# A change to a kernel

A Trainium2 kernel in raw Bass. Each change is traced through the code before it is run; then its result is given, and at the end why.

## The inputs

From the reference program:

~~~python
kernel_name = 'mk_xattn_ffn_d2_seqx_r8_cf6c20'
~~~

The reference program's inputs, by name, type and shape:

~~~text
x: float32 [2, 512, 128]
ctx_1024: float32 [2, 77, 128]
L0_xattn_Wqkv: float32 [384, 128]
L0_xattn_Wout: float32 [128, 128]
L0_xattn_b_out: float32 [128]
L0_xattn_Wgate: float32 [128, 128]
L0_xattn_b_gate: float32 [128]
L0_xattn_gamma: float32 [128]
L0_xattn_beta: float32 [128]
L0_ffn_Wg: float32 [128, 8]
L0_ffn_bg: float32 [8]
L0_ffn_W1: float32 [8, 128, 512]
L0_ffn_b1: float32 [8, 512]
L0_ffn_W2: float32 [8, 512, 128]
L0_ffn_b2: float32 [8, 128]
L1_xattn_W_Q: float32 [128, 128]
L1_xattn_b_Q: float32 [128]
L1_xattn_W_K: float32 [128, 128]
L1_xattn_b_K: float32 [128]
L1_xattn_W_V: float32 [128, 128]
L1_xattn_b_V: float32 [128]
L1_xattn_W_O: float32 [128, 128]
L1_xattn_b_O: float32 [128]
L1_ffn_router_w: float32 [8, 128]
L1_ffn_w1: float32 [8, 128, 512]
L1_ffn_w2: float32 [8, 512, 128]
~~~

## The kernel

This version passes the check below. Parts that the changes do not touch are left out, as marked.

~~~python
import numpy as np
import concourse.bass as bass
from concourse import mybir
from contextlib import ExitStack
B, T, D = 2, 512, 128
KV = 77
H, DH = 16, 8
P = 128
TILES = B * T // P
TB = T // P
KP = KV + 1
Q4 = 4
BN = 128
NEAR = P * BN // T + 2
LOW = 64
ST = 3 * H // Q4 * DH
GT = 2
GROUPS = TILES // GT
GQ = GT * P
UG = H // Q4
UNITS = UG * GROUPS
AHEAD = 2
RING = 4
E, K2 = 8, 2
FF = 512
FC = FF // P
SLOT = 384
SC = SLOT // P
PIECE = 2
PIECES = E // PIECE
RAWS = 3
NSLOT = E * SLOT
NPAIR = B * T * K2
ROW = D + 1
CAP_D = int(1.25 * B * T * K2 / E) + 1
EPS = 1e-5
SCALE = DH ** -0.5
GATE_DIV = float(np.float32(1.0) / np.float32(1.0 + 1e-6))
WARM_START = 11
WARM_SUM = 12
WARM_TAIL = [0, 0]
WARM_ROWS = [3, 3]
C_COS, C_SIN, C_MASK = 0, T, 2 * T
C_IOTA = C_MASK + Q4
C_PAIR = C_IOTA + E
C_BROW = C_PAIR + TILES * K2
C_BCOL = C_BROW + TB * KP
C_END = C_BCOL + TB * P
R_BOUT, R_BGATE, R_BO, R_BV, R_BG, R_B2 = 0, D, 2 * D, 3 * D, 4 * D, 4 * D + E
R_END = R_B2 + E * D
V_GAMMA, V_BETA, V_BOUT, V_BQ, V_BK, V_B1 = 0, 1, 2, 3, 4, 5
V_END = V_B1 + E * FC
W_FIRST = 5
W_NAMES = ["q0", "q0p", "k0", "k0p", "v0", "out0", "gate0", "q1", "k1", "v1", "o1"]
PE_STEPS = [dict(project=4, turn=8, logits=9, ranks=10, next_context=8, next_parts=10, next_keys=11,
                 turn3=6, logits3=8, ranks3=9),
            dict(project=4, turn=7, logits=7, ranks=9)]
DVE_STEPS = [dict(attended=5, projected3=6, residual3=6, hidden3=8, projected=7, residual=7, hidden=9,
                  choose=11, slots=12, next_context=12, next_parts=13, next_keys=14, choose3=10, slots3=11),
             dict(attended=5, residual=7, hidden=8, choose=10, slots=11)]
ACT_STEPS = [dict(tanh3=4, tanh=5, copies=8, turned=8),
             dict(copies=9, turned=7, kept3=6)]
POOL_STEPS = [dict(deviation=9, residual=12, send=14),
              dict(deviation=5, residual=7, send=10)]
PE_QUERIES = [[(-1, "tokens", 0), (-1, "tokens", 1), (-1, "queries", 0), (-1, "keys", 0), (-1, "stack", 0),
# ... lines 66 to 70 left out
ACT_QUERIES = [[(-1, "tokens", 0), (-1, "values", 0), (-1, "tokens", 1), (-1, "high", 0), (-1, "keys", 0),
# ... lines 72 to 76 left out
DVE_QUERIES = [[(-1, "keys", 0), (-1, "stack", 0), (-1, "rotated", 1), (0, "second", 1), (1, "stack", 1),
# ... lines 78 to 82 left out
GATE_TURN = 6
WEIGHT_TURNS = [[6, 7, 8, 9], [3, 4, 5, 6]]
def at_turn(queries, turn):
    return [(name, g) for when, name, g in queries if when == turn]
def due(steps, u):
    for name, delay in steps.items():
        g, rest = divmod(u - delay - (UG - 1), UG)
        if name[-1] == "3":
            if u == UNITS - 1 + delay:
                yield name[:-1], GROUPS - 1
        elif rest == 0 and 0 <= g < GROUPS and not (g == GROUPS - 1 and name + "3" in steps):
            yield name, g
# ... lines 95 to 98 left out
    def weights(out):
        inv = BN / out
        at = (np.arange(out) + 0.5) * inv - 0.5
        w = np.maximum(0.0, 1.0 - np.abs(at[None, :] - np.arange(BN)[:, None]) / max(inv, 1.0))
        return w / w.sum(axis=0, keepdims=True)
# ... lines 104 to 128 left out
def two_block_kernel(nc, x, ctx, consts, sq, cols, rows, wg, wr, wo, w1b, w2b, w1d, w2d, out):
    F32, BF16, U32 = mybir.dt.float32, mybir.dt.bfloat16, mybir.dt.uint32
    F32R = mybir.dt.float32r
    ALU = mybir.AluOpType
    ACT = mybir.ActivationFunctionType
    AX = mybir.AxisListType
    with ExitStack() as stack:
        def sb(name, shape, dt=F32):
            return stack.enter_context(nc.sbuf_tensor(name, shape, dt))
        def sem(name):
            return stack.enter_context(nc.semaphore(name))
        sent = [nc.dram_tensor(f"sent{m}", (NSLOT, ROW), F32, kind="Internal").ap() for m in range(2)]
        back = [nc.dram_tensor(f"back{m}", (NPAIR, D), F32, kind="Internal").ap() for m in range(2)]
# ... lines 142 to 145 left out
        router = sb("router", [P, 2, E])
# ... lines 147 to 155 left out
        hidk = sb("hidk", [P, TILES, K2, ROW])
# ... lines 157 to 168 left out
        inT = sb("inT", [P, B, T])
# ... lines 170 to 212 left out
        xhi = sb("xhi", [P, 2, SLOT], F32R)
        xlo = sb("xlo", [P, 2, SLOT], F32R)
        hT = sb("hT", [P, 2, FC, SLOT])
        outer = attT[:, 1, P:2 * P]
        gatef = xe[0:1, 0, 0, 0:D]
        gater = qhi[0:LOW + 1, 0, :]
        gateo = qlo[0:LOW + 1, 0, 0:D]
        ye = probT[:].rearrange("p g h q -> p (g h q)")[:, 0:E * SC * D].rearrange("p (e c d) -> p e c d", e=E, c=SC)
        got = xe[:].rearrange("p e c d -> p (e c d)")[:, 0:TILES * K2 * D]\
            .rearrange("p (t k d) -> p t k d", t=TILES, k=K2)
        raw = hT[:].rearrange("p a f s -> p (a f s)").rearrange("p (n e f) -> p n e f", e=PIECE, f=FF)
        most = sb("most", [P, 1])
        mostu = sb("mostu", [P, 1], U32)
        wover = sb("wover", [P, TILES, E])
        overh = hT[:].rearrange("p a f s -> p (a f s)")[:, 0:FC * T].rearrange("p (f t) -> p f t", f=FC)
        ps = stack.enter_context(nc.psum_tensor("ps", [P, 8, 512], F32))
        BS, BK, BND, BMX, BY, BR = 0, 2, 4, 5, 6, 7
        STACK_BANKS = [[BS, BY, BY, BY], [BS, BK, BY, BY]]
        def tokens_bank(g):
            return (BR, BND)[g % 2]
        def queries_bank(a, g):
            return (BY, BMX, BY, BND if a else BR)[g]
        def weight(name):
            return sqw[:, W_NAMES.index(name), :]
        s_ctx = sem("ctx_loaded")
        s_x = [sem(f"x_loaded{b}") for b in range(B)]
        s_sq = sem("square_weights_loaded")
        s_cst = sem("constants_loaded")
        s_cstb = sem("bias_factors_loaded")
        s_h = sem("first_norm")
        s_rows = sem("row_loads")
        s_blank = [sem(f"blank_rows{m}") for m in range(2)]
        s_w2 = [sem(f"second_weights{m}") for m in range(2)]
        s_w1 = [sem(f"first_weights_piece{k}") for k in range(PIECES)]
        s_w1hi = [sem(f"first_weights_high{m}") for m in range(2)]
        s_w1lo = [sem(f"first_weights_low{m}") for m in range(2)]
        s_xhi = [sem(f"expert_rows_high{m}") for m in range(2)]
        s_set = sem("constants_set")
        s_iset = sem("ident_steps")
        s_dve = sem("dve_order")
# ... lines 253 to 276 left out
        s_sc = [sem(f"scores{m}") for m in range(2)]
        s_peak = [sem(f"maxima{m}") for m in range(2)]
        s_pkT = [sem(f"maxima_transposed{m}") for m in range(2)]
        s_pkTsb = [sem(f"maxima_in_stack{m}") for m in range(2)]
# ... lines 281 to 298 left out
        s_hTp = [sem(f"moe_input_T{m}") for m in range(2)]
        s_hTsb = [sem(f"moe_input_T_sbuf{m}") for m in range(2)]
# ... lines 301 to 303 left out
        s_pick = [sem(f"picked{m}") for m in range(2)]
        s_rank = [sem(f"ranks{m}") for m in range(2)]
        s_slot = [sem(f"slots{m}") for m in range(2)]
# ... lines 307 to 324 left out
        CAP = [SLOT, CAP_D]
        EVEN = [c + c % 2 for c in CAP]
        def place(u):
            g, j = divmod(u, UG)
            return g // (GROUPS // B), GQ * g, j
        def stacked(a, g, i):
            return (qst[0:ST, 2 * i:2 * i + 2, GQ * g:GQ * g + GQ],
                    ps[0:ST, STACK_BANKS[a][g] + i, :].rearrange("p (j t) -> p j t", j=2))
        def chunk_rows(cap, c):
            return min(P, cap - P * c)
        def overflows(eng):
            eng.wait_ge(s_most, 1)
            return eng.If(eng.value_load(mostu[0:1, 0:1], min_val=0, max_val=B * T) > SLOT)
        block = stack.enter_context(nc.Block())
        @block.sync
        def _(sp):
# ... lines 341 to 346 left out
            sp.dma_start(row[:], rows.broadcast_to([P, R_END])).then_inc(s_rows, 16)
            sp.dma_start(router[:, 0, :], wg).then_inc(s_rows, 16)
            sp.dma_start(router[:, 1, :], wr).then_inc(s_rows, 16)
            sp.dma_start(outer, wo).then_inc(s_rows, 16)
            def blanks(m):
                for e in range(E):
                    sp.dma_start(sent[m][e * SLOT:(e + 1) * SLOT, :].rearrange("(c p) d -> p c d", p=P),
                                 blank[:]).then_inc(s_blank[m], 16)
                for n in range(TILES):
                    sp.dma_start(back[m][n * GQ:(n + 1) * GQ, :].rearrange("(c p) d -> p c d", p=P),
                                 blank[:, 0:K2, 0:D]).then_inc(s_blank[m], 16)
            def first_weights(m, k):
                if k >= RAWS:
                    sp.wait_ge(s_w1lo[m], k - RAWS + 1)
                w = (w1b, w1d)[m].rearrange("p (n e f) -> p n e f", e=PIECE, f=FF)
                sp.dma_start(raw[:, k % RAWS], w[:, k]).then_inc(s_w1[k], 16)
# ... lines 363 to 399 left out
        def _(pool):
# ... lines 401 to 417 left out
            def link(ins):
                step[0] += 1
                ins.then_inc(s_pool, 1)
                pool.wait_ge(s_pool, step[0])
            count = [0]
            def deviations(var, parts=P):
                count[0] += 1
                pool.wait_ge(s_var, count[0])
                link(pool.tensor_scalar_add(vare[0:parts, var], mv[0:parts, var, 1], EPS))
                pool.tensor_tensor(rstd[0:parts, var], vare[0:parts, var], power[0:parts, var],
                                   ALU.pow).then_inc(s_rstd, 1)
            def of_batch(b):
                return slice(TB * b, TB * b + TB)
            def of_group(g):
                return slice(GT * g, GT * g + GT)
            def send(m, g):
                pool.wait_ge(s_slot[m], g + 1)
                pool.wait_ge(s_hidk[m], g + 1)
                if g == 0:
                    pool.wait_ge(s_blank[m], 16 * (E + TILES))
                for t in range(GT * g, GT * g + GT):
                    for k in range(K2):
                        pool.indirect_dma_start(
                            sent[m], bass.IndirectOffsetOnAxis(ap=slotu[:, t, k:k + 1], axis=0),
                            hidk[:, t, k, :], None, bounds_check=NSLOT - 1, oob_is_err=False).then_inc(s_sent[m], 16)
            def residual(g):
                pool.wait_ge(s_hid[1], g + 1)
                if g == GROUPS - 1:
                    pool.wait_ge(s_kept, 1)
                pool.tensor_tensor(base[:, of_group(g), :], xres[:, of_group(g), :], hidk[:, of_group(g), 0, 0:D],
                                   ALU.add).then_inc(s_base, 1)
            def low_weights(m, k):
                pool.wait_ge(s_w1hi[m], k + 1)
                for e in range(PIECE):
                    for half in (slice(0, FF // 2), slice(FF // 2, FF)):
                        w = w1lo[:, PIECE * k + e, half]
                        part = pool.tensor_tensor(w, raw[:, k % RAWS, e, half],
                                                  w1hi[:, PIECE * k + e, half].bitcast(F32), ALU.subtract)
                        if e < PIECE - 1 or half.start == 0:
                            link(part)
                part.then_inc(s_w1lo[m], 1)
            def route(m):
                for u in range(UNITS + max(POOL_STEPS[m].values())):
                    if u in WEIGHT_TURNS[m]:
                        low_weights(m, WEIGHT_TURNS[m].index(u))
                    for name, g in due(POOL_STEPS[m], u):
                        if name == "deviation":
                            deviations(of_group(g))
                        elif name == "residual":
                            if m == 1:
                                residual(g)
                        else:
                            send(m, g)
# ... lines 471 to 484 left out
            def rotary_sum(g):
                pool.wait_ge(s_rope, g + 1)
                q = q32[:, g % 2, :]
                pool.tensor_tensor(q, q, ropeb[:, g % 2, :], ALU.add).then_inc(s_qsum, 1)
            def low_queries(g):
                pool.wait_ge(s_qhi, g + 1)
                if g >= 2:
                    pool.wait_ge(s_qrep, g - 1)
                pool.tensor_tensor(qlo[:, g % 2, :], q32[:, g % 2, :], qhi[:, g % 2, :].bitcast(F32), ALU.subtract)\
                    .then_inc(s_qlo, 1)
# ... lines 495 to 535 left out
        def _(act):
# ... lines 537 to 545 left out
            act.wait_ge(s_cstb, 16)
            act.copy(btok[:], cst[:, C_BCOL:C_BCOL + TB * P].rearrange("p (t k) -> p t k", t=TB))
            act.copy(bkey[:], cst[:, C_BROW:C_BROW + TB * KP].rearrange("p (t k) -> p t k", t=TB)).then_inc(s_bfac, 1)
            def high_weights(m, k):
                act.wait_ge(s_w1[k], 16 * (m + 1))
                act.copy(w1hi[:, PIECE * k:PIECE * k + PIECE, :], raw[:, k % RAWS]).then_inc(s_w1hi[m], 1)
            def load_table(func, n):
                act.activation(spare[0:1, n:n + 1], one[0:1, 0:1], func)
            def maxima(a, u):
                b, at, j = place(u)
                act.wait_ge(s_pkT[a], u + 1)
                act.copy(qst[ST:ST + Q4, j, at:at + GQ], ps[0:Q4, BMX, GQ * (u % 2):GQ * (u % 2) + GQ])\
                   .then_inc(s_pkTsb[a], 1)
            def attention(a, u):
                if u == 0:
                    maxima(a, 0)
                g, rest = divmod(u - AHEAD - 1, UG)
                if rest == UG - 1 and 0 <= g < GROUPS:
                    act.wait_ge(s_pv[a], UG * (g + 1))
                    if g >= 1:
                        act.wait_ge(s_att[a], g)
                    act.copy(numden, ps[:, BND, :].rearrange("p (i t) -> p i t", i=2)).then_inc(s_nd[a], 1)
                if u < UNITS:
                    act.wait_ge(s_st[a], u + 1)
                    if u >= RING:
                        act.wait_ge(s_pv[a], u - RING + 1)
                    act.activation(probT[0:KV, u % RING].rearrange("p (i q) t -> p i (q t)", i=2),
                                   ps[0:KV, BK:BK + 2, :], ACT.Exp).then_inc(s_exp[a], 1)
                if u + 1 < UNITS:
                    maxima(a, u + 1)
            def tanh(a, g):
                act.wait_ge(s_yz, g + 1)
                act.activation(norm[:, GT * g:GT * g + GT, :], ps[:, BY, :].rearrange("p (t n d) -> p t n d", t=GT, n=2)[:, :, 1],
                               ACT.Tanh, scale=0.5).then_inc(s_tanh, 1)
            def copies(m, g):
                act.wait_ge(s_hid[m], g + 1)
                s = slice(GT * g, GT * g + GT)
                act.copy(hidk[:, s, 1, 0:D], hidk[:, s, 0, 0:D]).then_inc(s_hidk[m], 1)
            def turned(m, g):
                act.wait_ge(s_hTp[m], g + 1)
                b, at = divmod(g, GROUPS // B)
                act.copy(inT[:, b, GQ * at:GQ * at + GQ], ps[:, BR, 0:GQ]).then_inc(s_hTsb[m], 1)
            def weights(m):
                act.wait_ge(s_dif[m], GROUPS)
                act.activation(wexp[:], wdif[:], ACT.Exp).then_inc(s_wexp[m], 1)
            def kept(m, g):
                act.wait_ge(s_var, 1 + 2 * B + 3 * GROUPS)
                act.copy(xres[:, GT * g:GT * g + GT, :], ps[:, BY, 0:GQ].rearrange("p (t d) -> p t d", t=GT))\
                   .then_inc(s_kept, 1)
            steps = dict(tanh=tanh, copies=copies, turned=turned, kept=kept)
            def experts(m):
                act.wait_ge(s_w1lo[m], PIECES)
                for e in range(E):
                    for f in range(FC):
                        n = FC * e + f
                        act.wait_ge(s_up[m], n + 1)
                        if e >= 2:
                            act.wait_ge(s_down[m], SC * (e - 1))
                        bias = col[:, V_B1 + n:V_B1 + n + 1] if m == 0 else 0.0
                        act.activation(hT[:, e % 2, f, 0:CAP[m]], ps[:, 2 + n % 4, 0:CAP[m]], ACT.Silu,
                                       bias=bias).then_inc(s_silu[m], 1)
            def keys_out(a):
                act.wait_ge(s_krep, a + 1)
                rep = ps[0:ST, BND:BND + 2, :].rearrange("p i (j c) -> p (i j) c", j=2)
                act.copy(krep[:], rep[:, :, 0:B * KP]).then_inc(s_krepsb, 1)
            def values_out():
                act.wait_ge(s_kv, 1)
                for b in range(B):
                    v = ps[0:KV, 3, b * D:(b + 1) * D].rearrange("p (g j d) -> p g j d", g=4, j=4)
                    for j in range(4):
                        last = act.copy(vpad[:, b, j:H:4, DH * j:DH * j + DH], v[:, :, j, :])
                last.then_inc(s_kvfree, 1)
            def attention_input(a, g):
                act.wait_ge(s_inTp, GROUPS * a + g + 1)
                b, at = divmod(g, GROUPS // B)
                dst = inT[:, b, GQ * at:GQ * at + GQ]
                if a == 0:
                    act.activation(dst, ps[:, tokens_bank(g), 0:GQ], ACT.Identity, scale=col[:, V_GAMMA:V_GAMMA + 1],
                                   bias=col[:, V_BETA:V_BETA + 1]).then_inc(s_inT, 1)
                else:
                    act.copy(dst, ps[:, tokens_bank(g), 0:GQ]).then_inc(s_inT, 1)
            def high_queries(a, g):
                if g >= 2:
                    act.wait_ge(s_qrep, GROUPS * a + g - 1)
                if a == 0:
                    act.wait_ge(s_qsum, g + 1)
                    act.copy(qhi[:, g % 2, :], q32[:, g % 2, :]).then_inc(s_qhi, 1)
                else:
                    act.wait_ge(s_q, GROUPS + g + 1)
                    act.activation(qhi[:, g % 2, :], ps[:, queries_bank(a, g), 0:GQ], ACT.Identity,
                                   bias=col[:, V_BQ:V_BQ + 1]).then_inc(s_qhi, 1)
            def stack_half(a, g):
                act.wait_ge(s_qrep, GROUPS * a + g + 1)
                act.copy(*stacked(a, g, 0)).then_inc(s_qstA, 1)
            def query_steps(a, turn):
                for name, g in at_turn(ACT_QUERIES[a], turn):
                    if name == "tokens":
                        attention_input(a, g)
                    elif name == "high":
                        high_queries(a, g)
                    elif name == "stack":
                        stack_half(a, g)
                    elif name == "values":
                        values_out()
                    elif a == 0:
                        keys_out(0)
# ... lines 652 to 683 left out
        def _(dve):
            order = {s_dve: 0, s_oorder: 0}
            def link(ins, on=s_dve):
                order[on] += 1
                ins.then_inc(on, 1)
                dve.wait_ge(on, order[on])
            def variances(src, n, at, parts=P):
                for k in range(n):
                    last = dve.bn_stats(stats[0:parts, at + k, :], src[:, k, :])
                link(last)
                for k in range(n):
                    last = dve.bn_aggr(mv[0:parts, at + k, :], stats[0:parts, at + k, :])
                last.then_inc(s_var, 1)
            group = [0]
            def normed(dst, src, n, at, parts=P):
                group[0] += 1
                dve.wait_ge(s_rstd, group[0])
                for k in range(n):
                    last = dve.tensor_scalar(dst[:, k, :], src[:, k, :], mv[0:parts, at + k, 0:1],
                                             rstd[0:parts, at + k:at + k + 1], ALU.subtract, ALU.mult)
                return last
            def attention(a, u):
                if u < UNITS:
                    dve.wait_ge(s_sc[a], u + 1)
                    s = ps[:, BS:BS + 2, 0:Q4 * KP].rearrange("p i (q k) -> p i q k", q=Q4)[:, :, :, 0:KV]
                    dve.tensor_reduce(peak[:, u % 2], s, AX.X, ALU.max, negate=True).then_inc(s_peak[a], 1)
            def rows_of(g):
                return slice(GT * g, GT * g + GT)
            def attended(a, g):
                dve.wait_ge(s_nd[a], g + 1)
                b, at = divmod(g, GROUPS // B)
                link(dve.reciprocal(rden, numden[:, 1]))
                dve.tensor_tensor(attT[:, b, GQ * at:GQ * at + GQ], numden[:, 0], rden, ALU.mult)\
                   .then_inc(s_att[a], 1)
            def projected(a, g):
                if g == GROUPS - 1:
                    return
                dve.wait_ge(s_tanh, g + 1)
                if g == 0:
                    dve.wait_ge(s_hbase, 2 * B)
                dve.tensor_tensor(ytok[:, rows_of(g), :], ps[:, BY, :].rearrange("p (t n d) -> p t n d", t=GT, n=2)[:, :, 0],
                                  hidb[:, rows_of(g), :], ALU.add).then_inc(s_yread, 1)
            def residual(a, g):
                s = rows_of(g)
                if a == 0:
                    dve.wait_ge(s_tanh, g + 1)
                    if g < GROUPS - 1:
                        dve.wait_ge(s_yread, g + 1)
                        link(dve.scalar_tensor_tensor(out=ytok[:, s, :], in0=norm[:, s, :], scalar=1.0, in1=ytok[:, s, :],
                                                      op0=ALU.add, op1=ALU.mult))
                    else:
                        y = ps[:, BY, :].rearrange("p (t n d) -> p t n d", t=GT, n=2)[:, :, 0]
                        dve.scalar_tensor_tensor(out=ytok[:, s, :], in0=norm[:, s, :], scalar=1.0, in1=y,
                                                 op0=ALU.add, op1=ALU.mult).then_inc(s_yread, 1)
                        dve.wait_ge(s_yread, GROUPS)
                    link(dve.scalar_tensor_tensor(out=xres[:, s, :], in0=ytok[:, s, :], scalar=0.5, in1=base[:, s, :],
                                                  op0=ALU.mult, op1=ALU.add))
                elif g == GROUPS - 1:
                    dve.wait_ge(s_yz, 2 * GROUPS)
                    variances(ps[:, BY, 0:GQ].rearrange("p (t d) -> p t d", t=GT), GT, GT * g)
                    return
                else:
                    dve.wait_ge(s_yz, GROUPS + g + 1)
                    bo = row[:, R_BO:R_BO + D].unsqueeze(1).broadcast_to([P, GT, D])
                    dve.tensor_tensor(ytok[:, s, :], ps[:, BY, 0:GQ].rearrange("p (t d) -> p t d", t=GT), bo, ALU.add)\
                       .then_inc(s_yread, 1)
                    dve.wait_ge(s_yread, GROUPS + g + 1)
                    link(dve.tensor_tensor(xres[:, s, :], xres[:, s, :], ytok[:, s, :], ALU.add))
                variances(xres[:, s, :], GT, GT * g)
            def hidden(m, g):
                if m == 1 and g == 0:
                    dve.wait_ge(s_sent[0], 16 * NPAIR // P)
                src = xres[:, rows_of(g), :]
                if m == 1 and g == GROUPS - 1:
                    dve.wait_ge(s_kept, 1)
                    src = ps[:, BY, 0:GQ].rearrange("p (t d) -> p t d", t=GT)
                normed(hidk[:, rows_of(g), 0, 0:D], src, GT, GT * g).then_inc(s_hid[m], 1)
            def choose(m, g):
                s = rows_of(g)
                dve.wait_ge(s_log[m], g + 1)
                lp = ps[:, BR, 0:GT * E].rearrange("p (t e) -> p t e", t=GT)
                if m == 0:
                    bg = gbias[:].unsqueeze(1).broadcast_to([P, GT, E])
                    link(dve.scalar_tensor_tensor(out=logit[:, s, :], in0=lp, scalar=GATE_DIV, in1=bg,
                                                  op0=ALU.mult, op1=ALU.add))
                else:
                    link(dve.tensor_copy(logit[:, s, :], lp))
                for t in range(GT * g, GT * g + GT):
                    last = dve.max(top[:, t, :], logit[:, t, :])
                link(last)
                for t in range(GT * g, GT * g + GT):
                    last = dve.max_index(topi[:, t, :], top[:, t, :], logit[:, t, :])
                order[s_dve] += 1
                last.then_inc(s_dve, 1)
                dve.tensor_tensor(wdif[:, s], top[:, s, 1], top[:, s, 0], ALU.subtract).then_inc(s_dif[m], 1)
                dve.wait_ge(s_dve, order[s_dve])
                link(dve.tensor_copy(topf[:, s, :], topi[:, s, 0:K2]))
                iota = cst[:, C_IOTA:C_IOTA + E].unsqueeze(1).unsqueeze(1).broadcast_to([P, GT, K2, E])
                link(dve.tensor_tensor(pick[:, s], topf[:, s, :].unsqueeze(3).broadcast_to([P, GT, K2, E]), iota,
                                       ALU.is_equal))
                dve.tensor_tensor(picked[:, s, :], pick[:, s, 0, :], pick[:, s, 1, :], ALU.add).then_inc(s_pick[m], 1)
            def chosen_so_far(m, g):
                t = GT * g
                dve.wait_ge(s_pick[m], g + 1)
                if g == 0:
                    dve.tensor_tensor(chosen[:, 1, :], picked[:, t, :], picked[:, t + 1, :], ALU.add)\
                       .then_inc(s_chosen[m], 1)
                else:
                    link(dve.tensor_tensor(chosen[:, g + 1, :], chosen[:, g, :], picked[:, t, :], ALU.add))
                    dve.tensor_tensor(chosen[:, g + 1, :], chosen[:, g + 1, :], picked[:, t + 1, :], ALU.add)\
                       .then_inc(s_chosen[m], 1)
            def slots(m, g):
                s = rows_of(g)
                if g < GROUPS - 1:
                    chosen_so_far(m, g)
                dve.wait_ge(s_rank[m], g + 1)
                rp = ps[:, BR, P:P + GT * E].rearrange("p (t e) -> p t e", t=GT)
                link(dve.tensor_tensor(ranked[:, s], pick[:, s], rp.unsqueeze(2).broadcast_to([P, GT, K2, E]), ALU.mult))
                link(dve.tensor_reduce(rank[:, s, :], ranked[:, s], AX.X, ALU.add))
                dve.tensor_scalar(over[:, s, :], rank[:, s, :], float(CAP[m]), float(NSLOT), ALU.is_ge, ALU.mult)
                link(dve.scalar_tensor_tensor(out=slot[:, s, :], in0=topf[:, s, :], scalar=float(SLOT),
                                              in1=rank[:, s, :], op0=ALU.mult, op1=ALU.add))
                dve.tensor_tensor(slotu[:, s, :], slot[:, s, :], over[:, s, :], ALU.add).then_inc(s_slot[m], 1)
                if m == 0 and g == GROUPS - 1:
                    link(dve.tensor_reduce(most[:], ps[:, BR, 2 * P:2 * P + E], AX.X, ALU.max))
                    dve.tensor_copy(mostu[:], most[:]).then_inc(s_most, 1)
            def keys_and_values(a):
                dve.wait_ge(s_kv, a + 1)
                kp = ps[:, 2, 0:B * KV].rearrange("p (b k) -> p b k", b=B)
                k = kT[:, :, 0:KV]
                if a == 0:
                    kr = ps[:, 2, 256:256 + B * KV].rearrange("p (b k) -> p b k", b=B)
                    cos = cst[:, C_COS:C_COS + KV].unsqueeze(1).broadcast_to([P, B, KV])
                    sin = cst[:, C_SIN:C_SIN + KV].unsqueeze(1).broadcast_to([P, B, KV])
                    link(dve.memset(kT[:, :, KV:KP], 0.0))
                    link(dve.scalar_tensor_tensor(out=k, in0=kp, scalar=SCALE, in1=cos, op0=ALU.mult, op1=ALU.mult))
                    link(dve.scalar_tensor_tensor(out=ropek[:], in0=kr, scalar=SCALE, in1=sin, op0=ALU.mult, op1=ALU.mult))
                    link(dve.tensor_tensor(k, k, ropek[:], ALU.add))
                else:
                    link(dve.tensor_scalar(k, kp, col[:, V_BK:V_BK + 1], SCALE, ALU.add, ALU.mult))
                link(dve.tensor_copy(khi[:], kT[:]))
                dve.tensor_tensor(klo[:], kT[:], khi[:].bitcast(F32), ALU.subtract).then_inc(s_ksplit, 1)
                for b in range(B if a == 1 else 0):
                    v = ps[0:KV, 3, b * D:(b + 1) * D].rearrange("p (g j d) -> p g j d", g=4, j=4)
                    for j in range(4):
                        dst = vpad[:, b, j:H:4, DH * j:DH * j + DH]
                        bv = row[0:KV, R_BV:R_BV + D].rearrange("p (g j d) -> p g j d", g=4, j=4)
                        last = dve.tensor_tensor(dst, v[:, :, j, :], bv[:, :, j, :], ALU.add)
                if a == 1:
                    last.then_inc(s_kvfree, 1)
            def stack_keys(a, b):
                dve.wait_ge(s_krepsb, a + 1)
                own = cst[0:ST, C_MASK:C_MASK + Q4].unsqueeze(1).unsqueeze(3).broadcast_to([ST, UG, Q4, KP])
                dve.tensor_tensor(kst[0:ST, b].rearrange("p (j q) k -> p j q k", j=UG),
                                  krep[:, :, b * KP:(b + 1) * KP].unsqueeze(2).broadcast_to([ST, UG, Q4, KP]), own,
                                  ALU.mult).then_inc(s_kvsb, 1)
            def next_context(m, g):
                if g == GROUPS - 1:
                    dve.wait_ge(s_ctxT, 2)
                    dve.tensor_copy(kinT[:], ps[:, BS, 0:B * KV].rearrange("p (b k) -> p b k", b=B)).then_inc(s_kin, 1)
            def next_parts(m, g):
                if g == GROUPS - 1:
                    keys_and_values(1)
            def next_keys(m, g):
                if g == GROUPS - 1:
                    for b in range(B):
                        stack_keys(1, b)
# ... lines 851 to 853 left out
            def queries(a, g):
                at = GQ * (g % (GROUPS // B))
                dve.wait_ge(s_q, g + 1)
                if g >= 2:
                    dve.wait_ge(s_qlo, g - 1)
                dve.tensor_tensor(q32[:, g % 2, :], ps[:, queries_bank(a, g), 0:GQ], cst[:, C_COS + at:C_COS + at + GQ], ALU.mult)
                dve.tensor_tensor(ropeb[:, g % 2, :], ps[:, queries_bank(a, g), GQ:2 * GQ], cst[:, C_SIN + at:C_SIN + at + GQ],
                                  ALU.mult).then_inc(s_rope, 1)
            def low_queries(a, g):
                dve.wait_ge(s_qhi, GROUPS + g + 1)
                if g >= 2:
                    dve.wait_ge(s_qrep, GROUPS + g - 1)
                dve.scalar_tensor_tensor(out=qlo[:, g % 2, :], in0=ps[:, queries_bank(a, g), 0:GQ], scalar=col[:, V_BQ:V_BQ + 1],
                                         in1=qhi[:, g % 2, :].bitcast(F32), op0=ALU.add, op1=ALU.subtract)\
                   .then_inc(s_qlo, 1)
            def first_queries():
                q = q32[:, 0, :]
                dve.wait_ge(s_rope, 1)
                dve.tensor_tensor(q, q, ropeb[:, 0, :], ALU.add).then_inc(s_qsum, 1)
                dve.wait_ge(s_qhi, 1)
                dve.tensor_tensor(qlo[:, 0, :], q, qhi[:, 0, :].bitcast(F32), ALU.subtract).then_inc(s_qlo, 1)
            def second_norm(b):
                s = slice(TB * b, TB * b + TB)
                normed(norm[:, s, :], hid[:, s, :], TB, TB * b).then_inc(s_norm, 1)
            def stack_half(a, g):
                dve.wait_ge(s_qrep, GROUPS * a + g + 1)
                dve.tensor_copy(*stacked(a, g, 1)).then_inc(s_qstD, 1)
            def experts(m):
                def rows(e):
                    dve.wait_ge(s_xT[m], e + 1)
                    if e >= 2:
                        dve.wait_ge(s_up[m], FC * (e - 1))
                    x = ps[:, e % 2, 0:EVEN[m]]
                    dve.tensor_copy(xhi[:, e % 2, 0:EVEN[m]], x).then_inc(s_xhi[m], 1)
                    dve.wait_ge(s_xhi[m], e + 1)
                    dve.tensor_tensor(xlo[:, e % 2, 0:EVEN[m]], x, xhi[:, e % 2, 0:EVEN[m]].bitcast(F32), ALU.subtract)\
                       .then_inc(s_xTsb[m], 1)
# ... lines 891 to 903 left out
                def weights():
                    dve.wait_ge(s_wexp[m], 1)
                    link(dve.tensor_scalar(wden[:], wexp[:], 1.0, None, ALU.add))
                    link(dve.reciprocal(wtok[:, :, 0], wden[:]))
                    link(dve.tensor_tensor(wtok[:, :, 1], wexp[:], wtok[:, :, 0], ALU.mult))
# ... lines 909 to 928 left out
            def before_attention(g):
                combine(0, g)
                dve.wait_ge(s_sum[0], GT * (g + 1))
                variances(xres[:, rows_of(g), :], GT, GT * g)
            def attention_norm(g):
                normed(norm[:, rows_of(g), :], xres[:, rows_of(g), :], GT, GT * g).then_inc(s_norm, 1)
# ... lines 935 to 977 left out
            def gate_weights():
                dve.wait_ge(s_gatep, 1)
                dve.wait_ge(s_qrep, 3)
                dve.wait_ge(s_rows, 80)
                dve.tensor_scalar(gbias[:], row[:, R_BG:R_BG + E], GATE_DIV, None, ALU.mult)
                dve.memset(gateo.bitcast(F32), 1.0)
                link(dve.memset(gater.bitcast(F32), 0.0))
                dve.tensor_copy(weight("gate0"), ps[:, BR, 0:D])
                link(dve.tensor_tensor(gatef, ps[0:1, BR, D:2 * D], row[0:1, R_BGATE:R_BGATE + D], ALU.add))
                link(dve.tensor_copy(gater[0:1, D:2 * D], gatef))
                dve.tensor_tensor(gater[LOW:LOW + 1, D:2 * D], gatef, gater[0:1, D:2 * D].bitcast(F32), ALU.subtract)\
                   .then_inc(s_gate, 1)
# ... lines 990 to 1027 left out
        def _(pe):
            def warm_up(n, bank=BR):
                for _ in range(n):
                    pe.matmul(ps[:, bank, 0:GQ], ident, blank[:, 0:2, 0:D], start=True, stop=True)
            def transposed(bank, src, n, parts=P):
                for k in range(n):
                    last = pe.matmul(ps[:, bank, k * parts:(k + 1) * parts], src(k), ident[0:parts, 0:parts],
                                     start=True, stop=True, is_transpose=True)
                return last
            def scores(a, u):
# ... lines 1038 to 1043 left out
                if u >= 1:
                    pe.wait_ge(s_peak[a], u)
                for i in range(GT):
                    last = pe.matmul(ps[:, BS + i, 0:Q4 * KP], qst[0:ST, j, at + i * P:at + (i + 1) * P],
# ... lines 1048 to 1050 left out
            def maxima(a, u):
                pe.wait_ge(s_peak[a], u + 1)
                if a == 0 and u == 0:
                    pe.wait_ge(s_rope, 2)
                for i in range(GT):
                    at = GQ * (u % 2) + i * P
                    last = pe.matmul(ps[0:Q4, BMX, at:at + P], peak[:, u % 2, i, :], identr[:], start=True, stop=True)
                last.then_inc(s_pkT[a], 1)
# ... lines 1059 to 1080 left out
            def attend(a, u):
                b, at, j = place(u)
                pe.wait_ge(s_exp[a], u + 1)
                if u == 0:
# ... lines 1085 to 1089 left out
                    pe.wait_ge(s_kvfree, a + 1)
                if j == 0 and u >= UG:
                    pe.wait_ge(s_nd[a], u // UG)
                for den in range(2):
                    for q in range(Q4):
                        w = onepad[:, j, :] if den else vpad[:, b, Q4 * q + j, :]
                        last = pe.matmul(ps[32 * q:32 * q + 32, BND, den * GQ:den * GQ + GQ], w,
                                         probT[0:KV, u % RING, q, :], start=(j == 0 and not den), stop=(j == UG - 1),
                                         skip_group_check=True)
                last.then_inc(s_pv[a], 1)
            def project(a, g):
# ... lines 1101 to 1103 left out
                if g >= 1:
                    pe.wait_ge(s_yread, GROUPS * a + g)
                    if a == 0:
                        pe.wait_ge(s_tanh, g)
                if a == 0 and g == 0:
                    pe.wait_ge(s_gate, 1)
                if a == 0 and folded:
                    pe.wait_ge(s_hbase, 2 * B)
                b, at = divmod(g, GROUPS // B)
                q0 = GQ * at
                both = sqw[:, W_NAMES.index("out0"):W_NAMES.index("gate0") + 1, :].rearrange("p n d -> p (n d)")
                for k in range(GT if folded else 0):
                    t = GT * g + k
                    if a == 0:
                        pe.matmul(ps[:, BY, k * GQ:(k + 1) * GQ], gateo, gater, start=(k == 0), stop=False,
                                  skip_group_check=True)
                        pe.matmul(ps[:, BY, k * GQ:k * GQ + D], ident, hidb[:, t, :], start=False, stop=False,
                                  skip_group_check=True)
                    else:
                        o = ps[:, BY, k * D:(k + 1) * D]
                        pe.matmul(o, ident, xres[:, t, :], start=(k == 0), stop=False, skip_group_check=True)
                        pe.matmul(o, one[0:1, :], row[0:1, R_BO:R_BO + D], start=False, stop=False,
                                  skip_group_check=True)
                if folded:
                    pe.wait_ge(s_att[a], g + 1)
                for k in range(GT):
                    tile = attT[:, b, q0 + k * P:q0 + (k + 1) * P]
                    if a == 0:
                        o = ps[:, BY, k * GQ:(k + 1) * GQ]
                        if not folded:
                            pe.matmul(o, gateo, gater, start=True, stop=False)
                        last = pe.matmul(o, tile, both, start=False, stop=True, skip_group_check=folded)
                    else:
                        last = pe.matmul(ps[:, BY, k * D:(k + 1) * D], tile, weight("o1"), start=not folded, stop=True,
                                         skip_group_check=folded)
                last.then_inc(s_yz, 1)
            def turn(m, g):
                pe.wait_ge(s_hid[m], g + 1)
                if g >= 1:
                    pe.wait_ge(s_slot[m], g)
                if m == 1 and g == 0:
                    pe.wait_ge(s_inT, 2 * GROUPS)
                transposed(BR, lambda k: hidk[:, GT * g + k, 0, 0:D], GT).then_inc(s_hTp[m], 1)
            def logits(m, g):
                pe.wait_ge(s_hTsb[m], g + 1)
                b, at = divmod(g, GROUPS // B)
                for k in range(GT):
                    q0 = GQ * at + k * P
                    last = pe.matmul(ps[:, BR, k * E:(k + 1) * E], inT[:, b, q0:q0 + P], router[:, m, :],
                                     start=True, stop=True)
                last.then_inc(s_log[m], 1)
            def ranks(m, g):
                pe.wait_ge(s_pick[m], g + 1)
                if g >= 1:
                    pe.wait_ge(s_chosen[m], g)
                def summed(at, parts):
                    for i, (by, counts) in enumerate(parts):
                        last = pe.matmul(ps[:, BR, at:at + E], by[:], counts, start=(i == 0), stop=(i == len(parts) - 1))
                    return last
                t = GT * g
                earlier = [(ones, chosen[:, g, :])] if g >= 1 else []
                for k in range(GT):
                    last = summed(P + k * E, earlier + [(ones, picked[:, t + i, :]) for i in range(k)]
                                  + [(tri, picked[:, t + k, :])])
                if m == 0 and g == GROUPS - 1:
                    last = summed(2 * P, earlier + [(ones, picked[:, t + i, :]) for i in range(GT)])
                last.then_inc(s_rank[m], 1)
            def project_kv(a):
                pe.wait_ge(s_kin, a + 1)
                names = (("k0", 0), ("k0p", 256)) if a == 0 else (("k1", 0),)
                for name, at in names:
                    pe.matmul(ps[:, 2, at:at + B * KV], weight(name), kinT[:].rearrange("p b k -> p (b k)"),
                              start=True, stop=True)
                for b in range(B):
                    last = pe.matmul(ps[0:KV, 3, b * D:(b + 1) * D], kinT[:, b, :], weight(f"v{a}"),
                                     start=True, stop=True)
                last.then_inc(s_kv, 1)
            def stack_k(a):
                pe.wait_ge(s_ksplit, a + 1)
                if a == 0:
                    pe.wait_ge(s_inT, 2)
                n = ST // 3
                for j in range(UG):
                    for i, part in enumerate((khi, khi, klo)):
                        last = pe.matmul(ps[n * i:n * i + n, BND + j // 2, 256 * (j % 2):256 * (j % 2) + B * KP],
                                         ident[:, n * j:n * j + n], part[:].bitcast(F32).rearrange("p b k -> p (b k)"),
                                         start=True, stop=True)
                last.then_inc(s_krep, 1)
            def next_context(m, g):
                if g == GROUPS - 1:
                    pe.wait_ge(s_peak[0], UNITS)
                    transposed(BS, lambda k: ctxs[:, k, :], B, KV).then_inc(s_ctxT, 1)
            def next_parts(m, g):
                if g == GROUPS - 1:
                    pe.wait_ge(s_exp[0], UNITS)
                    project_kv(1)
            def next_keys(m, g):
                if g == GROUPS - 1:
                    pe.wait_ge(s_nd[0], GROUPS)
                    stack_k(1)
            steps = dict(project=project, turn=turn, logits=logits, ranks=ranks, next_context=next_context,
                         next_parts=next_parts, next_keys=next_keys)
            def gate_weights():
                pe.wait_ge(s_rows, 80)
                pe.wait_ge(s_cst, 16)
                pe.wait_ge(s_qstA, GROUPS)
                pe.wait_ge(s_qstD, GROUPS)
                pe.matmul(ps[:, BR, 0:D], outer, weight("gate0"), start=True, stop=True)
                pe.matmul(ps[0:1, BR, D:2 * D], col[:, V_BOUT:V_BOUT + 1], weight("gate0"), start=True, stop=True)\
                  .then_inc(s_gatep, 1)
# ... lines 1214 to 1228 left out
            def tokens_in(a, g):
                pe.wait_ge(s_norm, g // (GROUPS // B) + 1 if a == 0 else B + g + 1)
                if g >= 2:
                    pe.wait_ge(s_inT, GROUPS * a + g - 1)
                elif g == 1 and a == 1:
                    pe.wait_ge(s_krepsb, 2)
                if a == 0 and g == 2:
                    pe.wait_ge(s_qstA, 2)
                    pe.wait_ge(s_qstD, 2)
                if a == 0 and g == 3:
                    pe.wait_ge(s_krepsb, 1)
                transposed(tokens_bank(g), lambda k: norm[:, GT * g + k, :], GT).then_inc(s_inTp, 1)
            def project_q(a, g):
                b, at = divmod(g, GROUPS // B)
                q = inT[:, b, GQ * at:GQ * at + GQ]
                pe.wait_ge(s_inT, GROUPS * a + g + 1)
                if a == 0 and g == 1:
                    pe.wait_ge(s_krepsb, 1)
                if g >= 2:
                    pe.wait_ge(s_rope if a == 0 else s_qlo, g - 1 if a == 0 else GROUPS + g - 1)
                last = pe.matmul(ps[:, queries_bank(a, g), 0:GQ], weight(f"q{a}"), q, start=True, stop=True)
                if a == 0:
                    last = pe.matmul(ps[:, queries_bank(a, g), GQ:2 * GQ], weight("q0p"), q, start=True, stop=True)
                last.then_inc(s_q, 1)
            def query_steps(a, turn):
                for name, g in at_turn(PE_QUERIES[a], turn):
                    if name == "tokens":
                        tokens_in(a, g)
                    elif name == "queries":
                        project_q(a, g)
                    elif name == "keys":
                        stack_k(0)
                    else:
                        stack_q(a, g)
# ... lines 1263 to 1285 left out
            def experts(m):
                cap = CAP[m]
                pe.wait_ge(s_w2[m], 16)
                pe.wait_ge(s_w1lo[m], PIECES)
                pe.wait_ge(s_slot[m], GROUPS)
                if m == 0:
                    pe.wait_ge(s_most, 1)
                    pe.wait_ge(s_kvfree, 2)
                def rows_in(e):
                    pe.wait_ge(s_xe[e], 16 * (m + 1))
                    if e >= 2:
                        pe.wait_ge(s_xTsb[m], e - 1)
                    for c in range(SC):
                        n = chunk_rows(EVEN[m], c)
                        last = pe.matmul(ps[:, e % 2, c * P:c * P + n], xe[0:n, e, c, 0:D], ident[0:n, 0:n],
                                         start=True, stop=True, is_transpose=True)
                    last.then_inc(s_xT[m], 1)
                def up(e, f):
                    n = FC * e + f
                    if n >= 4:
                        pe.wait_ge(s_silu[m], n - 3)
                    out = ps[:, 2 + n % 4, 0:EVEN[m]]
                    high, low = xhi[:, e % 2, 0:EVEN[m]], xlo[:, e % 2, 0:EVEN[m]]
                    pe.wait_ge(s_xhi[m], e + 1)
                    pe.matmul(out, w1hi[:, e, f * P:(f + 1) * P], high, start=True, stop=False)
                    pe.matmul(out, w1lo[:, e, f * P:(f + 1) * P], high, start=False, stop=False)
                    pe.wait_ge(s_xTsb[m], e + 1)
                    pe.matmul(out, w1hi[:, e, f * P:(f + 1) * P], low, start=False, stop=True).then_inc(s_up[m], 1)
                def down(e, c):
                    pe.wait_ge(s_silu[m], FC * (e + 1))
                    n, k = chunk_rows(cap, c), SC * e + c
                    if k >= 2:
                        pe.wait_ge(s_ye[m], k - 1)
                    for f in range(FC):
                        last = pe.matmul(ps[0:n, 6 + k % 2, c * P:(c + 1) * P], hT[:, e % 2, f, c * P:c * P + n],
                                         w2[:, e, f, :], start=(f == 0), stop=(f == FC - 1))
                    last.then_inc(s_down[m], 1)
# ... lines 1323 to 1334 left out
            pe.wait_ge(s_ctxn, 1)
            transposed(0, lambda k: ctxn[:, k, :], B, KV).then_inc(s_ctxT, 1)
            warm_up(WARM_START)
            pe.wait_ge(s_sq, 16)
# ... lines 1339 to 1365 left out
def partner(w):
    return w.reshape(D, H, 2, DH // 2)[:, :, ::-1, :].reshape(D, D)
def grouped(w):
    return w.reshape(-1, Q4, H // Q4, DH).transpose(0, 2, 1, 3).reshape(-1, D)
def kernel(x, ctx_1024, L0_xattn_Wqkv, L0_xattn_Wout, L0_xattn_b_out, L0_xattn_Wgate, L0_xattn_b_gate,
# ... lines 1371 to 1385 left out
    def up(w):
        return w.transpose(1, 0, 2).reshape(P, E * FF)
    def down(w):
        return w.reshape(E, FC, P, D).transpose(2, 0, 1, 3).reshape(P, E * FC * D)
# ... lines 1390 to 1398 left out
    args = [nc.dram_tensor(k, v.shape, mybir.dt.from_np(v.dtype), kind="ExternalInput").ap() for k, v in arrays.items()]
    out = nc.dram_tensor("out", (B, T, D), mybir.dt.float32, kind="ExternalOutput").ap()
# ... lines 1401 to 1404 left out
~~~

## The check

Each version is built for the chip and then run in the instruction-level simulator with its race detector on. The run must end, and the outputs must be finite and agree with the reference within bounds. A version can fail by a data race, a semaphore race, a deadlock, NaN or inf, wrong values, a read of memory that it has not written, or a refusal by the build. The simulator fills memory that was never written with NaN and refuses most reads of bytes that still belong to an earlier tile.

## Change 1, to the kernel above

~~~diff
--- before.py
+++ after.py
@@ -228,6 +228,8 @@
         ps = stack.enter_context(nc.psum_tensor("ps", [P, 8, 512], F32))
         BS, BK, BND, BMX, BY, BR = 0, 2, 4, 5, 6, 7
         STACK_BANKS = [[BS, BY, BY, BY], [BS, BK, BY, BY]]
+        def turn_bank(m, g):
+            return BS + 1 if m == 0 and g == GROUPS - 1 else BR
         def tokens_bank(g):
             return (BR, BND)[g % 2]
         def queries_bank(a, g):
@@ -584,7 +586,7 @@
             def turned(m, g):
                 act.wait_ge(s_hTp[m], g + 1)
                 b, at = divmod(g, GROUPS // B)
-                act.copy(inT[:, b, GQ * at:GQ * at + GQ], ps[:, BR, 0:GQ]).then_inc(s_hTsb[m], 1)
+                act.copy(inT[:, b, GQ * at:GQ * at + GQ], ps[:, turn_bank(m, g), 0:GQ]).then_inc(s_hTsb[m], 1)
             def weights(m):
                 act.wait_ge(s_dif[m], GROUPS)
                 act.activation(wexp[:], wdif[:], ACT.Exp).then_inc(s_wexp[m], 1)
@@ -1139,13 +1141,17 @@
                 last.then_inc(s_yz, 1)
             def turn(m, g):
                 pe.wait_ge(s_hid[m], g + 1)
-                if g >= 1:
+                if turn_bank(m, g) != BR:
+                    pe.wait_ge(s_peak[0], UNITS)
+                elif g >= 1:
                     pe.wait_ge(s_slot[m], g)
                 if m == 1 and g == 0:
                     pe.wait_ge(s_inT, 2 * GROUPS)
-                transposed(BR, lambda k: hidk[:, GT * g + k, 0, 0:D], GT).then_inc(s_hTp[m], 1)
+                transposed(turn_bank(m, g), lambda k: hidk[:, GT * g + k, 0, 0:D], GT).then_inc(s_hTp[m], 1)
             def logits(m, g):
                 pe.wait_ge(s_hTsb[m], g + 1)
+                if g >= 1:
+                    pe.wait_ge(s_pick[m], g)
                 b, at = divmod(g, GROUPS // B)
                 for k in range(GT):
                     q0 = GQ * at + k * P
@@ -1156,6 +1162,7 @@
                 pe.wait_ge(s_pick[m], g + 1)
                 if g >= 1:
                     pe.wait_ge(s_chosen[m], g)
+                    pe.wait_ge(s_slot[m], g)
                 def summed(at, parts):
                     for i, (by, counts) in enumerate(parts):
                         last = pe.matmul(ps[:, BR, at:at + E], by[:], counts, start=(i == 0), stop=(i == len(parts) - 1))
~~~

### Trace

1. Hunks.
- `turn_bank(m, g)`: bank `BS + 1` = 1 for m=0, g=3 (GROUPS = 4, UNITS = 16); otherwise BR = 7.
- ACT `turned`: reads `ps[:, turn_bank, 0:256]` into `inT`; semaphores unchanged.
- PE `turn`: for (0,3) waits `s_peak[0] >= 16` in place of `s_slot[0] >= 3`, and transposes into bank 1.
- PE `logits`: new wait `s_pick[m] >= g` for g ≥ 1.
- PE `ranks`: new wait `s_slot[m] >= g` for g ≥ 1.

2. Schedule from `due`, m=0: a plain step falls at u = 4g+3+delay, a "3" step at u = 15+delay.
- PE: turn(2) 19, logits(2) 20, ranks(2) 21, turn(3) 21 (after ranks(2) in dict order), next_context 23, logits(3) 23 (after next_context), ranks(3) 24, project(3) 19.
- ACT: turned(2) 19, turned(3) 23.
- DVE: hidden(2) 20, choose(2) 22, slots(2) 23, hidden(3) 23 (before slots(2) in dict order), choose(3) 25, slots(3) 26, next_context 27.

3. Earlier users of bank 1. `scores` writes `ps[:, BS + i, ...]` with i = 1, and DVE `tensor_reduce` reads `BS:BS + 2`, incrementing `s_peak[0]` on completion. The last read is u=15, giving 16; the new wait covers it. `stacked` with STACK_BANKS[0][0] + 1 = 1 is read by DVE `stack_half` during the query steps; `gate_weights` on PE waits `s_qstD >= GROUPS`, and `project(0,0)` waits `s_gate`, so that read is long complete. `shifted_scores` and the PE `attention` are partly left out.

4. Neighbour in bank 0. `next_context` writes `transposed(BS, ..., B, KV)`, columns 0:154 of bank 0, and DVE reads `ps[:, BS, 0:B*KV]`. That is a different bank from 1, so no collision with ACT's read.

5. Write to read of bank 1. `turned(0,3)` waits `s_hTp[0] >= 4`, incremented on the last transpose; the Trainium skill, "PSUM — Partial Sum Buffer", states that matmuls start and complete in program order. Both 128-column halves of 0:256 are written, fp32, within one bank. ACT may read PSUM.

6. Later writers of bank 1. Does anything overwrite it before ACT's copy ends? `logits(0,3)` waits `s_hTsb[0] >= 4`, the increment on that copy. Every later PE instruction, `rows_in(1)` into `ps[:, 1]` and second-block stacking or scores included, is behind that wait. Between turn(3) at 21 and logits(3) at 23, PE prints only next_context (bank 0); scores ended at u=15.

7. The dropped wait `s_slot[0] >= 3`. It kept PE out of BR until slots(0,2) had read `ps[:, BR, P:P+16]`. PE writes to BR afterwards:
- ranks(0,3) writes columns 128:144 and 256:264, now waiting `s_slot[0] >= 3`; also `s_pick >= 4`. Ordered.
- logits(0,3) writes columns 0:16, waiting `s_pick[0] >= 3` (choose(0,2) has finished reading 0:16) and `s_hTsb[0] >= 4`. Neither names slots(0,2).

8. Is logits(0,3) ordered after slots(0,2) by some chain? Chain: logits(0,3) ← `s_hTsb` 4 ← turned(0,3) ← `s_hTp` 4 ← turn(0,3) ← `s_hid[0] >= 4` ← DVE hidden(0,3). Within DVE turn 23, `due` walks the dict: `hidden3` precedes `slots`. So hidden(0,3) is issued before slots(0,2), and `s_hid` = 4 says nothing of slots(0,2). `s_pick >= 3` comes from choose(0,2) at turn 22, also earlier. `next_context` waits only `s_peak`. No printed line closes it.

9. What then overlaps. DVE `link(dve.tensor_tensor(ranked[:, s], pick[:, s], rp...))` reads bank 7 columns 128:144, all partitions, while PE writes bank 7 columns 0:16, all partitions. The bytes are disjoint, but the same PSUM page states that two engines on one bank × quadrant collide even at disjoint columns, and that guards must go by bank, not address. The `start=True` only clears bits, so the rank data itself survive. In time, slots(0,2) needs three short DVE ops after hidden(3), while logits needs a transpose and an ACT copy first, so the read likely ends earlier; that is timing, not ordering, and the race detector counts unordered bank conflicts.

10. Deadlock of the new waits? logits(m,g) waits choose(g-1), already implied by ranks(g-1) earlier on PE. ranks(0,3) waits slots(0,2), which needs ranks(0,2) at PE turn 21, already issued. turn(0,3) waits `s_peak` 16, reached at DVE turn 15. For m=1, and for g = 1, 2 of m=0, `turn` still waits `s_slot >= g`, so the added waits are already met. No cycle.

11. Weighing. Bank 1 is guarded on both sides and there is no deadlock. The remaining fault is logits(0,3) writing BR with no order against the slots(0,2) read of BR, structurally unordered on every schedule. The forecast is a data race reported as a PSUM bank conflict; a pass follows only if conflicts are judged by bytes or by actual overlap in time.

Verdict before the run: it fails with a data race (chance of passing: 35 in 100).

### Result

The version failed with a data race.

~~~text
PsumBankConflict: PSUM bank conflict (core 0): PE WRITE(ps) and the earlier DVE READ(ps) both use PSUM bank 7, partitions 0-31, and nothing orders them: the earlier instruction is DVE instruction #186 and engine PE is only synchronized with DVE instructions through #183.
Prior Instruction I-1687 : DVE TensorTensor wait:S[ranks0]>=3 out=[dt.float32@ranked_set+64:[[128, 128], [1, 32]]] in=[dt.float32@pick_set+64:[[128, 128], [1, 32]], dt.float32@ps_set+3712:[[4096, 128], [8, 2], [0, 2], [1, 8]]] op=AluOpType.mult  update:S[dve_order]++1
Current Instruction I-3067 :  PE Matmult wait:S[picked0]>=3 out=[dt.float32@ps_set+3584:[[4096, 128], [1, 8]]] in=[dt.float32@router_set:[[16, 128], [1, 8]], dt.float32@inT_set+768:[[1024, 128], [1, 128]]] start_tensor_calc=True stop_tensor_calc=True tile_size=(128, 128) tile_position=(0, 0) 
~~~

## Trying a fix

Steps 8 and 9 found it: I-3067, the PE logits write behind `picked0` >= 3, and I-1687, DVE #186 in `slots(0, 2)`, share bank 7; PE knows DVE only through #183. `logits` must wait for `s_slot[m]` >= g. Waiting there leaves the early bank-1 transpose free.

~~~diff
--- before.py
+++ after.py
@@ -1152,5 +1152,5 @@
                 pe.wait_ge(s_hTsb[m], g + 1)
                 if g >= 1:
-                    pe.wait_ge(s_pick[m], g)
+                    pe.wait_ge(s_slot[m], g)
                 b, at = divmod(g, GROUPS // B)
                 for k in range(GT):
~~~

The slot increment follows both the read of the ranks and the earlier read of the logits in `choose`, so all of group 2's reads of bank 7 precede the write. The new risk is a deadlock, but `slots(0, 2)` needs only `ranks(0, 2)`, and `hidden(0, 3)` before it needs `project(0, 3)`; both stand earlier on PE. For the other groups `turn` already waits as much. A left-out user of bank 1 or 7 remains a small risk, so a pass is likely. Chance of passing: 90 in 100.

The patched version passed the check.

The run confirms that `s_slot[m]` >= g in `logits` closes the race without a deadlock; the patched version was not run on a chip. It is a cure: the bank-1 transpose stays early, while `logits(0, 3)` gives up any overlap with `slots(0, 2)`. "needs only `ranks(0, 2)`" is too narrow: `chosen_so_far` also waits for `s_pick[m]`, which DVE raises itself. The same wait in `ranks` is now redundant and could go.

## Why change 1 failed

The Trainium skill, "PSUM — Partial Sum Buffer", gives the rule: two engines must not use one bank × quadrant unordered. Before the change, `pe.wait_ge(s_slot[m], g)` in `turn` kept PE out of BR until `slots(m, g-1)` had read it.

A chip is exposed too: by that page an overlap raises `PSUM_COLLISION` and can corrupt the read. Whether the two overlap in time was not run.

The trace in hindsight. Step 8 decided it, by the order of `hidden3` and `slots` in DVE turn 23, and step 9 named the pair that the message reports. Both hold.

The result settles the doubt in step 11: the checker judges by bank and by ordering, not by bytes or by overlap in time. The remark in step 9 that the read "likely ends earlier" was a guess, not run. Steps 2, 3, 6 and 8 assumed that the left-out loops issue the steps in `due` order; the message's #183 and #186 fit that order for step 8, and the pass of the patched version does not contradict it.

To carry over. When a stage moves to another PSUM bank and its wait is dropped, list every later access that still goes to the old bank and check that each is ordered against the other engines' accesses to the same quadrants of that bank. A wait that covers only the reader of the same columns is not enough.
